# A change to a kernel

A Trainium2 kernel in raw Bass. Each change is traced through the code before it is run; then its result is given, and at the end why.

## The inputs

From the reference program:

~~~python
kernel_name = 'mk_adj_resnorm_d1_adj_r2_b193d0'
_drawn_inputs = setup_inputs
def setup_inputs(seed: int=0):
    np.random.seed(seed)
    _w = jnp.asarray
    def _rec_inputs():
        import jax
        import jax.numpy as jnp
        _gk = jax.random.key(seed)
        x = 7.22e-05 + 1 * jax.random.normal(jax.random.fold_in(_gk, 1), (128, 64, 512), jnp.float32)
        _w = (1.0 + jnp.arange(64, dtype=jnp.float32)) ** (-0.5)
        _w = _w / _w.mean()
        _pij = jnp.clip(0.125 * _w[:, None] * _w[None, :], 0.0, 1.0)
        _a = jax.random.uniform(jax.random.fold_in(_gk, 2), (128, 64, 64)) < _pij
        _a = jnp.logical_or(_a, jnp.eye(64, dtype=bool))
        adj = _a.astype(jnp.int32)
        return (x, adj)
    x, adj = _rec_inputs()
    def _L0_gnn_setup():
        import jax, jax.numpy as jnp
        import numpy as np
        import math
        D_MODEL = 512
        N_HEADS = 16
        D_HEAD = D_MODEL // N_HEADS
        B, S = (4, 1024)
        key = jax.random.key(seed)
        ks = jax.random.split(key, 10)
        x = jax.random.normal(ks[0], (B, S, D_MODEL), dtype=jnp.float32)
        mask = jax.random.randint(ks[1], (B, S, S), 0, 2, dtype=jnp.int32)
        eye = jnp.eye(S, dtype=jnp.int32)[None]
        mask = jnp.maximum(mask, eye)
        std = 1.0 / math.sqrt(D_MODEL)
        Wq = jax.random.normal(ks[2], (D_MODEL, D_MODEL), dtype=jnp.float32) * std
        Wk = jax.random.normal(ks[3], (D_MODEL, D_MODEL), dtype=jnp.float32) * std
        Wv = jax.random.normal(ks[4], (D_MODEL, D_MODEL), dtype=jnp.float32) * std
        Wo = jax.random.normal(ks[5], (D_MODEL, D_MODEL), dtype=jnp.float32) * std
        bq = jnp.zeros((D_MODEL,), dtype=jnp.float32)
        bk = jnp.zeros((D_MODEL,), dtype=jnp.float32)
        bv = jnp.zeros((D_MODEL,), dtype=jnp.float32)
        bo = jnp.zeros((D_MODEL,), dtype=jnp.float32)
        return {'x': x, 'mask': mask, 'Wq': Wq, 'bq': bq, 'Wk': Wk, 'bk': bk, 'Wv': Wv, 'bv': bv, 'Wo': Wo, 'bo': bo}
    _L0_gnn_all = _L0_gnn_setup()
    _L0_gnn_in = {k: v for k, v in _L0_gnn_all.items() if k in ('Wq', 'bq', 'Wk', 'bk', 'Wv', 'bv', 'Wo', 'bo')}
    del _L0_gnn_all
    return {'x': x, 'adj': adj, 'L0_gnn_Wq': _L0_gnn_in['Wq'], 'L0_gnn_bq': _L0_gnn_in['bq'], 'L0_gnn_Wk': _L0_gnn_in['Wk'], 'L0_gnn_bk': _L0_gnn_in['bk'], 'L0_gnn_Wv': _L0_gnn_in['Wv'], 'L0_gnn_bv': _L0_gnn_in['bv'], 'L0_gnn_Wo': _L0_gnn_in['Wo'], 'L0_gnn_bo': _L0_gnn_in['bo']}
def setup_inputs(seed=0):
    import zlib
    import numpy as np
    out = dict(_drawn_inputs(seed))
    spreads = {'L0_gnn_bq': (0.0, 0.1),
     'L0_gnn_bk': (0.0, 0.1),
     'L0_gnn_bv': (0.0, 0.1),
     'L0_gnn_bo': (0.0, 0.1)}
    factors = {}
    for name, (base, spread) in spreads.items():
        noise = np.random.default_rng([zlib.crc32(name.encode()), seed]).standard_normal(out[name].shape)
        drawn = base * np.exp(spread * noise) if base else spread * noise
        out[name] = jnp.asarray(drawn.astype(out[name].dtype))
    for name, factor in factors.items():
        out[name] = (out[name] * factor).astype(out[name].dtype)
    return out
~~~

## The kernel

This version passes the check below.

~~~python
import concourse.bass as bass
from concourse import mybir
from contextlib import ExitStack
def graph_attention_layernorm(nc, xT, x, adj, Wq, bq, Wk, bk, Wv, bv, Wo, bo, out):
    F32 = mybir.dt.float32
    F32R = mybir.dt.float32r
    I32 = mybir.dt.int32
    ALU = mybir.AluOpType
    ACT = mybir.ActivationFunctionType
    AX = mybir.AxisListType
    BATCHES, NODES, D = x.shape
    HEADS = 16
    DH = D // HEADS
    P = 128
    CH = D // P
    HC = P // DH
    PAIRS = BATCHES // 2
    GP = 4
    GN = GP * P
    SCALE = float(DH) ** -0.5
    NEG = -1.0e30
    EPS = 1e-5
    V_LAG, S_LAG, T_LAG, O_LAG = 3, 4, 5, 6
    AHEAD = 4
    STEPS = PAIRS + O_LAG
    TURN = 8
    LOOP_END = PAIRS - TURN
    xT_v = xT.rearrange("(c p) n -> p c n", p=P)
    x_v = x.rearrange("b n d -> (b n) d")
    out_v = out.rearrange("b n d -> (b n) d")
    adj_v = adj.rearrange("(t b) q k -> (b q) t k", b=2)
    ctx = ExitStack()
    with ctx:
        def sb(name, shape, dt=F32):
            return ctx.enter_context(nc.sbuf_tensor(name, shape, dt))
        def pb(name, shape):
            return ctx.enter_context(nc.psum_tensor(name, shape, F32))
        def sem(name):
            return ctx.enter_context(nc.semaphore(name))
        w_hi = {n: sb(f"w{n}_hi", [P, CH, D], F32R) for n in "qkvo"}
        w_lo = {n: sb(f"w{n}_lo", [P, CH, D], F32R) for n in "qkvo"}
        w_stage = sb("w_stage", [P, 2, CH, D])
        x_raw = sb("x_raw", [P, 2, CH, P])
        x_hi = sb("x_hi", [P, 2, CH, GN], F32R)
        x_lo = sb("x_lo", [P, 2, CH, GN], F32R)
        qT = sb("qT", [P, 2, CH, GN])
        kT = sb("kT", [P, 2, CH, GN])
        v_sb = sb("v_sb", [P, 2, D])
        k_diag = sb("k_diag", [P, 2, CH, 2, HC, NODES])
        scores = sb("scores", [P, 2, HEADS, NODES])
        probsT = sb("probsT", [P, HEADS, 2, NODES])
        oT = sb("oT", [P, CH, 2, NODES])
        oT_hi = sb("oT_hi", [P, CH, P], F32R)
        oT_lo = sb("oT_lo", [P, CH, P], F32R)
        resid = sb("resid", [P, 2, D])
        bo_rows = sb("bo_rows", [P, D])
        bq_col = sb("bq_col", [P, CH])
        bk_col = sb("bk_col", [P, CH])
        bv_col = sb("bv_col", [P, CH])
        adj_sb = sb("adj_sb", [P, GP, NODES], I32)
        no_edge = sb("no_edge", [P, GP, NODES])
        row_max = sb("row_max", [P, 2, HEADS])
        row_sum = sb("row_sum", [P, 2, HEADS])
        row_inv = sb("row_inv", [P, 2, HEADS])
        stats = sb("stats", [P, nc.vector.BN_STATS_DIM])
        mean_var = sb("mean_var", [P, 2, 2])
        var_eps = sb("var_eps", [P, 1])
        rstd = sb("rstd", [P, 2])
        minus_half = sb("minus_half", [P, 1])
        ps_v = pb("ps_v", [P, D])
        ps_qk = [pb(f"ps_qk{i}", [P, GN]) for i in range(2)]
        ps_out = pb("ps_out", [P, D])
        ps_scores = pb("ps_scores", [P, HEADS, NODES])
        ps_oT = pb("ps_oT", [P, CH, 2, NODES])
        x_first_in = [sem(f"x_first_in{c}") for c in range(CH)]
        wq_in = [sem(f"wq_in{c}") for c in range(CH)]
        weights_in = {n: sem(f"weights_in_{n}") for n in "kvo"}
        biases_in = sem("biases_in")
        bo_in = sem("bo_in")
        x_raw_in = [sem(f"x_raw_in{i}") for i in range(2)]
        adj_in = sem("adj_in")
        resid_in = [sem(f"resid_in{i}") for i in range(2)]
        stored = [sem(f"stored{i}") for i in range(2)]
        half_ready = sem("half_ready")
        k_diag_zero = sem("k_diag_zero")
        probsT_zero = sem("probsT_zero")
        w_hi_ready = sem("w_hi_ready")
        w_vo_hi_ready = sem("w_vo_hi_ready")
        w_lo_ready = sem("w_lo_ready")
        x_hi_ready = sem("x_hi_ready")
        x_lo_ready = sem("x_lo_ready")
        v_done = sem("v_done")
        v_ready = sem("v_ready")
        qk_done = [sem(f"qk{i}_done") for i in range(2)]
        qk_out = [sem(f"qk{i}_out") for i in range(2)]
        k_diag_ready = sem("k_diag_ready")
        scores_done = sem("scores_done")
        no_edge_ready = sem("no_edge_ready")
        scores_masked = sem("scores_masked")
        max_ready = sem("max_ready")
        shifted = sem("shifted")
        exp_ready = sem("exp_ready")
        sum_ready = sem("sum_ready")
        inv_ready = sem("inv_ready")
        probs_ready = sem("probs_ready")
        probsT_ready = sem("probsT_ready")
        attended = sem("attended")
        oT_ready = sem("oT_ready")
        oT_hi_ready = sem("oT_hi_ready")
        oT_lo_ready = sem("oT_lo_ready")
        projected = sem("projected")
        resid_biased = sem("resid_biased")
        y_ready = sem("y_ready")
        stats_ready = sem("stats_ready")
        mean_var_ready = sem("mean_var_ready")
        var_eps_ready = sem("var_eps_ready")
        rstd_ready = sem("rstd_ready")
        normed = sem("normed")
        waits_passed = {e: sem(f"waits_passed{i}") for i, e in enumerate((nc.gpsimd, nc.vector))}
        block = ctx.enter_context(nc.Block())
        def steps(engine, step):
            for s in range(TURN):
                step(s, s)
            with engine.Fori(1, LOOP_END // TURN) as turn:
                for j in range(TURN):
                    step(turn * TURN + j, TURN + j)
            for s in range(LOOP_END, STEPS):
                step(s, s)
        def has_pair(r, lag):
            return 0 <= r - lag < PAIRS
        def wait(engine, semaphore, value):
            if not isinstance(value, int) or value > 0:
                engine.wait_ge(semaphore, value)
        def wait_apart(engine, semaphore, value):
            wait(engine, semaphore, value)
            if not isinstance(value, int):
                engine.sem_inc(waits_passed[engine], 1)
        def qk_chunk(r, i):
            u = 2 * (r % GP) + i
            return "qk"[u // CH], u % CH
        x_first = scores[:].rearrange("p a h k -> p (a h k)").rearrange("p (c n) -> p c n", n=GN)
        staged = {"q": qT[:, 1], "k": kT[:, 1], "v": w_stage[:, 0], "o": w_stage[:, 1]}
        @block.sync
        def _(sp):
            def load_x(s, r):
                sp.dma_start(x_raw[:, r % 2], xT_v[:, :, bass.ds(s * P, P)]).then_inc(x_raw_in[r % 2], 16)
            for c in range(CH):
                sp.dma_start(x_first[:, c, :], xT_v[:, c, 0:GN]).then_inc(x_first_in[c], 16)
                sp.dma_start(staged["q"][:, c, :], Wq[c * P:(c + 1) * P, :]).then_inc(wq_in[c], 16)
            sp.dma_start(staged["k"], Wk.rearrange("(c p) n -> p c n", p=P)).then_inc(weights_in["k"], 16)
            for n, w in (("v", Wv), ("o", Wo)):
                sp.dma_start(staged[n], w.rearrange("(c p) n -> p c n", p=P)).then_inc(weights_in[n], 16)
            for t in range(AHEAD, AHEAD + 2):
                load_x(t, t)
            sp.dma_start(adj_sb[:], adj_v[:, 0:GP, :]).then_inc(adj_in, 16)
            sp.dma_start(bo_rows[:], bo.partition_broadcast(P)).then_inc(bo_in, 16)
            for i in range(2):
                sp.dma_start(resid[:, i, :], x_v[i * P:(i + 1) * P, :]).then_inc(resid_in[i], 16)
            def step(s, r):
                if r % GP == 0 and has_pair(r, S_LAG) and r < PAIRS:
                    sp.wait_ge(scores_masked, s - S_LAG + 1)
                    sp.dma_start(adj_sb[:], adj_v[:, bass.ds(s, GP), :]).then_inc(adj_in, 16)
                if r + AHEAD + 2 < PAIRS:
                    sp.wait_ge(x_lo_ready, s + AHEAD + 1)
                    load_x(s + AHEAD + 2, r)
                if has_pair(r, O_LAG):
                    par = r % 2
                    sp.wait_ge(normed, s - O_LAG + 1)
                    sp.dma_start(out_v[bass.ds((s - O_LAG) * P, P), :],
                                 resid[:, par, :]).then_inc(stored[par], 16)
                    if has_pair(r + 2, O_LAG):
                        sp.wait_ge(stored[par], (s - O_LAG - par) * 8 + 16)
                        sp.dma_start(resid[:, par, :],
                                     x_v[bass.ds((s - O_LAG + 2) * P, P), :]).then_inc(resid_in[par], 16)
            steps(sp, step)
            for i in range(2):
                sp.wait_ge(stored[i], 16 * (PAIRS // 2))
        @block.gpsimd
        def _(pool):
            with nc.allow_non_contiguous_dma("three biases of 512 values, one per partition and chunk"):
                for col, b in ((bq_col, bq), (bk_col, bk), (bv_col, bv)):
                    pool.dma_start(col[:], b.rearrange("(c p) -> p c", p=P)).then_inc(biases_in, 16)
            nc.gpsimd.memset(minus_half[:], -0.5).then_inc(half_ready, 1)
            for c in range(CH):
                pool.wait_ge(x_hi_ready, c + 1)
                nc.gpsimd.tensor_tensor(x_lo[:, 0, c, :], x_first[:, c, :], x_hi[:, 0, c, :].bitcast(F32),
                                        ALU.subtract).then_inc(x_lo_ready, 1)
            nc.gpsimd.memset(k_diag[:], 0.0).then_inc(k_diag_zero, 1)
            nc.gpsimd.memset(probsT[:], 0.0).then_inc(probsT_zero, 1)
            pool.wait_ge(bo_in, 16)
            pool.wait_ge(half_ready, 1)
            def step(s, r):
                par = r % 2
                if has_pair(r, O_LAG):
                    pool.wait_ge(oT_hi_ready, s - O_LAG + 1)
                    nc.gpsimd.tensor_tensor(oT_lo[:], oT[:].rearrange("p c b q -> p c (b q)"),
                                            oT_hi[:].bitcast(F32), ALU.subtract).then_inc(oT_lo_ready, 1)
                if r + AHEAD < PAIRS:
                    gpar, n = (r // GP + 1) % 2, slice(r % GP * P, (r % GP + 1) * P)
                    pool.wait_ge(x_hi_ready, s + AHEAD + 1)
                    nc.gpsimd.tensor_tensor(x_lo[:, gpar, :, n], x_raw[:, par], x_hi[:, gpar, :, n].bitcast(F32),
                                            ALU.subtract).then_inc(x_lo_ready, 1)
                if has_pair(r, O_LAG):
                    pool.wait_ge(resid_in[par], (s - O_LAG - par) * 8 + 16)
                    nc.gpsimd.tensor_tensor(resid[:, par, :], resid[:, par, :], bo_rows[:],
                                            ALU.add).then_inc(resid_biased, 1)
                if has_pair(r, S_LAG):
                    pool.wait_ge(max_ready, s - S_LAG + 1)
                    nc.gpsimd.tensor_tensor(scores[:, par], scores[:, par],
                                            row_max[:, par, :].unsqueeze(2).to_broadcast([P, HEADS, NODES]),
                                            ALU.subtract).then_inc(shifted, 1)
                if has_pair(r, O_LAG):
                    pool.wait_ge(var_eps_ready, s - O_LAG + 1)
                    nc.gpsimd.tensor_tensor(rstd[:, par:par + 1], var_eps[:], minus_half[:],
                                            ALU.pow).then_inc(rstd_ready, 1)
                if has_pair(r, S_LAG):
                    pool.wait_ge(inv_ready, s - S_LAG + 1)
                    nc.gpsimd.tensor_tensor(scores[:, par], scores[:, par],
                                            row_inv[:, par, :].unsqueeze(2).to_broadcast([P, HEADS, NODES]),
                                            ALU.mult).then_inc(probs_ready, 1)
            steps(pool, step)
        @block.scalar
        def _(act):
            for c in range(CH):
                act.wait_ge(x_first_in[c], 16)
                nc.scalar.copy(x_hi[:, 0, c, :], x_first[:, c, :]).then_inc(x_hi_ready, 1)
                act.wait_ge(wq_in[c], 16)
                nc.scalar.copy(w_hi["q"][:, c, :], staged["q"][:, c, :]).then_inc(w_hi_ready, 1)
            act.wait_ge(biases_in, 48)
            def qk_to_sbuf(s, r, i):
                gpar = (r // GP) % 2
                kind, m = qk_chunk(r, i)
                dst, bias = (qT, bq_col) if kind == "q" else (kT, bk_col)
                act.wait_ge(qk_done[i], s + 1)
                nc.scalar.activation(dst[:, gpar, m, :], ps_qk[i][:], ACT.Identity,
                                     bias=bias[:, m:m + 1]).then_inc(qk_out[i], 1)
            def spread_keys(s, r):
                par, gpar, j = r % 2, ((r - S_LAG) // GP) % 2, r % GP
                if j == 0:
                    act.wait_ge(qk_out[1], s)
                if r == S_LAG:
                    act.wait_ge(k_diag_zero, 1)
                wait(act, scores_done, s - S_LAG - 1)
                for h in range(HC):
                    q = slice(h * DH, (h + 1) * DH)
                    last = nc.scalar.copy(
                        k_diag[q, par, :, :, h, :],
                        kT[q, gpar, :, j * P:(j + 1) * P].rearrange("p c (b k) -> p c b k", b=2))
                last.then_inc(k_diag_ready, 1)
            def step(s, r):
                par = r % 2
                if r == 1:
                    act.wait_ge(weights_in["k"], 16)
                    for c in range(CH):
                        nc.scalar.copy(w_hi["k"][:, c, :], staged["k"][:, c, :]).then_inc(w_hi_ready, 1)
                if has_pair(r, S_LAG):
                    act.wait_ge(v_done, s - S_LAG + 1)
                    wait(act, attended, s - S_LAG - 1)
                    nc.scalar.copy(v_sb[:, par, :], ps_v[:]).then_inc(v_ready, 1)
                if has_pair(r, O_LAG):
                    act.wait_ge(oT_ready, s - O_LAG + 1)
                    nc.scalar.copy(oT_hi[:], oT[:].rearrange("p c b q -> p c (b q)")).then_inc(oT_hi_ready, 1)
                if r + AHEAD < PAIRS:
                    gpar, n = (r // GP + 1) % 2, slice(r % GP * P, (r % GP + 1) * P)
                    act.wait_ge(x_raw_in[par], (s - par) * 8 + 16)
                    nc.scalar.copy(x_hi[:, gpar, :, n], x_raw[:, par]).then_inc(x_hi_ready, 1)
                if has_pair(r + 1, S_LAG) and (r + 1) % GP != 0:
                    spread_keys(s + 1, r + 1)
                if r < PAIRS:
                    qk_to_sbuf(s, r, 0)
                if has_pair(r, S_LAG):
                    act.wait_ge(shifted, s - S_LAG + 1)
                    nc.scalar.activation(scores[:, par], scores[:, par], ACT.Exp, scale=SCALE).then_inc(exp_ready, 1)
                if r < PAIRS:
                    qk_to_sbuf(s, r, 1)
                if has_pair(r + 1, S_LAG) and (r + 1) % GP == 0:
                    spread_keys(s + 1, r + 1)
            steps(act, step)
        @block.vector
        def _(dve):
            for i, n in enumerate("qkvo"):
                if n == "k":
                    dve.wait_ge(weights_in["k"], 16)
                if n in "vo":
                    dve.wait_ge(weights_in[n], 16)
                    for c in range(CH):
                        nc.vector.tensor_copy(w_hi[n][:, c, :], staged[n][:, c, :]).then_inc(w_vo_hi_ready, 1)
                for c in range(CH):
                    if n in "qk":
                        dve.wait_ge(w_hi_ready, CH * i + c + 1)
                    else:
                        dve.wait_ge(w_vo_hi_ready, CH * (i - 2) + c + 1)
                    nc.vector.tensor_tensor(w_lo[n][:, c, :], staged[n][:, c, :], w_hi[n][:, c, :].bitcast(F32),
                                            ALU.subtract).then_inc(w_lo_ready, 1)
            dve.wait_ge(biases_in, 48)
            def step(s, r):
                par = r % 2
                if has_pair(r, O_LAG):
                    dve.wait_ge(attended, s - O_LAG + 1)
                    nc.vector.tensor_tensor(oT[:], ps_oT[:],
                                            bv_col[:].unsqueeze(2).unsqueeze(3).to_broadcast([P, CH, 2, NODES]),
                                            ALU.add).then_inc(oT_ready, 1)
                if has_pair(r, S_LAG):
                    j = r % GP
                    if j == 0:
                        dve.wait_ge(adj_in, (s - S_LAG) * 4 + 16)
                        nc.vector.tensor_scalar(no_edge[:], adj_sb[:], 0, NEG, ALU.is_equal,
                                                ALU.mult).then_inc(no_edge_ready, 1)
                        dve.wait_ge(no_edge_ready, s // GP)
                    dve.wait_ge(scores_done, s - S_LAG + 1)
                    nc.vector.tensor_tensor(scores[:, par], ps_scores[:],
                                            no_edge[:, j:j + 1, :].to_broadcast([P, HEADS, NODES]),
                                            ALU.add).then_inc(scores_masked, 1)
                    dve.wait_ge(scores_masked, s - S_LAG + 1)
                    nc.vector.reduce_max(row_max[:, par, :], scores[:, par], AX.X).then_inc(max_ready, 1)
                if has_pair(r, T_LAG):
                    if r == T_LAG:
                        dve.wait_ge(probsT_zero, 1)
                    dve.wait_ge(probs_ready, s - T_LAG + 1)
                    for b in range(2):
                        for qh in range(2):
                            for kh in range(2):
                                src, dst = b * NODES + qh * DH, b * NODES + kh * DH
                                last = nc.vector.transpose(
                                    probsT[dst:dst + DH, :, b, qh * DH:(qh + 1) * DH],
                                    scores[src:src + DH, 1 - par, :, kh * DH:(kh + 1) * DH])
                    last.then_inc(probsT_ready, 1)
                if has_pair(r, O_LAG):
                    dve.wait_ge(projected, s - O_LAG + 1)
                    dve.wait_ge(resid_biased, s - O_LAG + 1)
                    nc.vector.tensor_tensor(resid[:, par, :], ps_out[:], resid[:, par, :],
                                            ALU.add).then_inc(y_ready, 1)
                    dve.wait_ge(y_ready, s - O_LAG + 1)
                    nc.vector.bn_stats(stats[:], resid[:, par, :]).then_inc(stats_ready, 1)
                    wait_apart(dve, stats_ready, s - O_LAG + 1)
                    nc.vector.bn_aggr(mean_var[:, par, :], stats[:]).then_inc(mean_var_ready, 1)
                    dve.wait_ge(mean_var_ready, s - O_LAG + 1)
                    nc.vector.tensor_scalar(var_eps[:], mean_var[:, par, 1:2], EPS, None,
                                            ALU.add).then_inc(var_eps_ready, 1)
                if has_pair(r, S_LAG):
                    dve.wait_ge(exp_ready, s - S_LAG + 1)
                    nc.vector.reduce_sum(row_sum[:, par, :], scores[:, par], AX.X).then_inc(sum_ready, 1)
                    dve.wait_ge(sum_ready, s - S_LAG + 1)
                    nc.vector.reciprocal(row_inv[:, par, :], row_sum[:, par, :]).then_inc(inv_ready, 1)
                if has_pair(r, O_LAG):
                    dve.wait_ge(rstd_ready, s - O_LAG + 1)
                    nc.vector.tensor_scalar(resid[:, par, :], resid[:, par, :], mean_var[:, par, 0:1],
                                            rstd[:, par:par + 1], ALU.subtract, ALU.mult).then_inc(normed, 1)
            steps(dve, step)
        @block.tensor
        def _(pe):
            def split_matmuls(dst, lhs, rhs, ready=lambda c: None):
                for c in range(CH):
                    ready(c)
                    (l_hi, l_lo), (r_hi, r_lo) = lhs(c), rhs(c)
                    nc.tensor.matmul(dst, l_hi, r_hi, start=(c == 0), stop=False)
                    nc.tensor.matmul(dst, l_hi, r_lo, start=False, stop=False)
                    last = nc.tensor.matmul(dst, l_lo, r_hi, start=False, stop=(c == CH - 1))
                return last
            def project_qk(s, r, i):
                gpar = (r // GP) % 2
                kind, m = qk_chunk(r, i)
                cols = slice(m * P, (m + 1) * P)
                def ready(c):
                    if kind == "q" and r < GP:
                        pe.wait_ge(w_lo_ready, c + 1)
                        pe.wait_ge(x_lo_ready, c + 1)
                    if kind == "k" and r < GP:
                        pe.wait_ge(w_lo_ready, CH + c + 1)
                split_matmuls(ps_qk[i][:], lambda c: (w_hi[kind][:, c, cols], w_lo[kind][:, c, cols]),
                              lambda c: (x_hi[:, gpar, c, :], x_lo[:, gpar, c, :]), ready).then_inc(qk_done[i], 1)
            def step(s, r):
                par = r % 2
                if has_pair(r, S_LAG):
                    gpar, j = ((r - S_LAG) // GP) % 2, r % GP
                    pe.wait_ge(k_diag_ready, s - S_LAG + 1)
                    wait(pe, scores_masked, s - S_LAG)
                    for c in range(CH):
                        for b in range(2):
                            n0 = j * P + b * NODES
                            last = nc.tensor.matmul(
                                ps_scores[b * NODES:(b + 1) * NODES, c * HC:(c + 1) * HC, :],
                                qT[:, gpar, c, n0:n0 + NODES], k_diag[:, par, c, b, :, :], start=True, stop=True)
                    last.then_inc(scores_done, 1)
                def project_out():
                    if r == O_LAG:
                        pe.wait_ge(w_lo_ready, 4 * CH)
                    pe.wait_ge(oT_lo_ready, s - O_LAG + 1)
                    wait(pe, y_ready, s - O_LAG)
                    split_matmuls(ps_out[:], lambda c: (oT_hi[:, c, :], oT_lo[:, c, :]),
                                  lambda c: (w_hi["o"][:, c, :], w_lo["o"][:, c, :])).then_inc(projected, 1)
                for i in range(2):
                    if r < PAIRS:
                        if i == 0 and r and r % GP == 0:
                            pe.wait_ge(x_lo_ready, s + GP)
                        wait(pe, qk_out[i], s)
                        project_qk(s, r, i)
                    if i == 0 and has_pair(r, O_LAG):
                        project_out()
                if has_pair(r, V_LAG):
                    gpar, j = ((r - V_LAG) // GP) % 2, (r - V_LAG) % GP
                    if r == V_LAG:
                        pe.wait_ge(w_lo_ready, 3 * CH)
                    wait(pe, v_ready, s - V_LAG)
                    n = slice(j * P, (j + 1) * P)
                    split_matmuls(ps_v[:], lambda c: (x_hi[:, gpar, c, n], x_lo[:, gpar, c, n]),
                                  lambda c: (w_hi["v"][:, c, :], w_lo["v"][:, c, :])).then_inc(v_done, 1)
                if has_pair(r, T_LAG):
                    pe.wait_ge(probsT_ready, s - T_LAG + 1)
                    pe.wait_ge(v_ready, s - T_LAG + 1)
                    wait(pe, oT_ready, s - T_LAG)
                    for h in range(HEADS):
                        quad, c = h % HC, h // HC
                        last = nc.tensor.matmul(ps_oT[quad * DH:(quad + 1) * DH, c, :, :],
                                                v_sb[:, 1 - par, h * DH:(h + 1) * DH], probsT[:, h, :, :],
                                                start=True, stop=True)
                    last.then_inc(attended, 1)
            steps(pe, step)
_INS = ["x", "adj", "L0_gnn_Wq", "L0_gnn_bq", "L0_gnn_Wk", "L0_gnn_bk",
        "L0_gnn_Wv", "L0_gnn_bv", "L0_gnn_Wo", "L0_gnn_bo"]
def kernel(**inputs):
    import numpy as np
    import concourse.bacc as bacc
    from concourse.bass_utils import run_bass_kernel_spmd
    nc = bacc.Bacc("TRN2", target_bir_lowering=False, num_devices=1)
    x = np.asarray(inputs["x"])
    arrays = {"in_xT": np.ascontiguousarray(x.reshape(-1, x.shape[-1]).T)}
    for name in _INS:
        arrays[f"in_{name}"] = np.ascontiguousarray(inputs[name])
    aps = [nc.dram_tensor(k, a.shape, mybir.dt.from_np(a.dtype), kind="ExternalInput").ap()
           for k, a in arrays.items()]
    out = nc.dram_tensor("out", x.shape, mybir.dt.float32, kind="ExternalOutput").ap()
    graph_attention_layernorm(nc, *aps, out)
    r = run_bass_kernel_spmd(nc, [arrays], core_ids=[0])
    return r.results[0]["out"]
~~~

## The check

Each version is built for the chip and then run in the instruction-level simulator with its race detector on. The run must end, and the outputs must be finite and agree with the reference within bounds. A version can fail by a data race, a semaphore race, a deadlock, NaN or inf, wrong values, a read of memory that it has not written, or a refusal by the build. The simulator fills memory that was never written with NaN and refuses most reads of bytes that still belong to an earlier tile. The race detector takes semaphore waits and drains, with what follows from them, as order. Queue order serves between TensorE's matmuls and transposes, except in the row-tile case below; on another engine it does not order a compute instruction's write after an earlier compute instruction's read, whatever the distance. It also counts as data races, when nothing orders them, two engines on one PSUM bank and 32-partition quadrant, reads included; two matmuls from different row tiles of one tiling mode into one bank and quadrant; and two Pool instructions in which different Q7 cores both read or both write the same 16 partitions, the cores being counted from each operand's start partition. A wait on an engine's compute instruction covers its earlier compute instructions. Most reads of SBUF or PSUM bytes last written under another tensor's name are refused, padding included.

## Change 1, to the kernel above

~~~diff
--- before.py
+++ after.py
@@ -25,6 +25,7 @@
     STEPS = PAIRS + O_LAG
     TURN = 8
     LOOP_END = PAIRS - TURN
+    HALVES = ((0, CH // 2), (CH // 2, CH))
     xT_v = xT.rearrange("(c p) n -> p c n", p=P)
     x_v = x.rearrange("b n d -> (b n) d")
     out_v = out.rearrange("b n d -> (b n) d")
@@ -108,6 +109,9 @@
         oT_ready = sem("oT_ready")
         oT_hi_ready = sem("oT_hi_ready")
         oT_lo_ready = sem("oT_lo_ready")
+        oT_part_ready = sem("oT_part_ready")
+        oT_hi_part_ready = sem("oT_hi_part_ready")
+        oT_lo_part_ready = sem("oT_lo_part_ready")
         projected = sem("projected")
         resid_biased = sem("resid_biased")
         y_ready = sem("y_ready")
@@ -147,13 +151,16 @@
             for c in range(CH):
                 sp.dma_start(x_first[:, c, :], xT_v[:, c, 0:GN]).then_inc(x_first_in[c], 16)
                 sp.dma_start(staged["q"][:, c, :], Wq[c * P:(c + 1) * P, :]).then_inc(wq_in[c], 16)
+            with nc.allow_non_contiguous_dma("three biases of 512 values, one per partition and chunk"):
+                for col, b in ((bq_col, bq), (bk_col, bk), (bv_col, bv)):
+                    sp.dma_start(col[:], b.rearrange("(c p) -> p c", p=P)).then_inc(biases_in, 16)
+            for t in range(AHEAD, AHEAD + 2):
+                load_x(t, t)
             sp.dma_start(staged["k"], Wk.rearrange("(c p) n -> p c n", p=P)).then_inc(weights_in["k"], 16)
+            sp.dma_start(bo_rows[:], bo.partition_broadcast(P)).then_inc(bo_in, 16)
             for n, w in (("v", Wv), ("o", Wo)):
                 sp.dma_start(staged[n], w.rearrange("(c p) n -> p c n", p=P)).then_inc(weights_in[n], 16)
-            for t in range(AHEAD, AHEAD + 2):
-                load_x(t, t)
             sp.dma_start(adj_sb[:], adj_v[:, 0:GP, :]).then_inc(adj_in, 16)
-            sp.dma_start(bo_rows[:], bo.partition_broadcast(P)).then_inc(bo_in, 16)
             for i in range(2):
                 sp.dma_start(resid[:, i, :], x_v[i * P:(i + 1) * P, :]).then_inc(resid_in[i], 16)
             def step(s, r):
@@ -177,9 +184,6 @@
                 sp.wait_ge(stored[i], 16 * (PAIRS // 2))
         @block.gpsimd
         def _(pool):
-            with nc.allow_non_contiguous_dma("three biases of 512 values, one per partition and chunk"):
-                for col, b in ((bq_col, bq), (bk_col, bk), (bv_col, bv)):
-                    pool.dma_start(col[:], b.rearrange("(c p) -> p c", p=P)).then_inc(biases_in, 16)
             nc.gpsimd.memset(minus_half[:], -0.5).then_inc(half_ready, 1)
             for c in range(CH):
                 pool.wait_ge(x_hi_ready, c + 1)
@@ -191,7 +195,13 @@
             pool.wait_ge(half_ready, 1)
             def step(s, r):
                 par = r % 2
-                if has_pair(r, O_LAG):
+                if r >= PAIRS:
+                    for i, (c0, c1) in enumerate(HALVES):
+                        pool.wait_ge(oT_hi_part_ready, 2 * (s - PAIRS) + i + 1)
+                        nc.gpsimd.tensor_tensor(oT_lo[:, c0:c1], oT[:, c0:c1].rearrange("p c b q -> p c (b q)"),
+                                                oT_hi[:, c0:c1].bitcast(F32),
+                                                ALU.subtract).then_inc(oT_lo_part_ready, 1)
+                elif has_pair(r, O_LAG):
                     pool.wait_ge(oT_hi_ready, s - O_LAG + 1)
                     nc.gpsimd.tensor_tensor(oT_lo[:], oT[:].rearrange("p c b q -> p c (b q)"),
                                             oT_hi[:].bitcast(F32), ALU.subtract).then_inc(oT_lo_ready, 1)
@@ -253,11 +263,20 @@
                     act.wait_ge(weights_in["k"], 16)
                     for c in range(CH):
                         nc.scalar.copy(w_hi["k"][:, c, :], staged["k"][:, c, :]).then_inc(w_hi_ready, 1)
+                if r >= PAIRS:
+                    act.wait_ge(attended, s - O_LAG + 1)
+                    for i, (c0, c1) in enumerate(HALVES):
+                        for c in range(c0, c1):
+                            last = nc.scalar.activation(oT[:, c], ps_oT[:, c], ACT.Identity, bias=bv_col[:, c:c + 1])
+                        last.then_inc(oT_part_ready, 1)
+                        act.wait_ge(oT_part_ready, 2 * (s - PAIRS) + i + 1)
+                        nc.scalar.copy(oT_hi[:, c0:c1], oT[:, c0:c1].rearrange("p c b q -> p c (b q)")
+                                       ).then_inc(oT_hi_part_ready, 1)
                 if has_pair(r, S_LAG):
                     act.wait_ge(v_done, s - S_LAG + 1)
                     wait(act, attended, s - S_LAG - 1)
                     nc.scalar.copy(v_sb[:, par, :], ps_v[:]).then_inc(v_ready, 1)
-                if has_pair(r, O_LAG):
+                if r < PAIRS and has_pair(r, O_LAG):
                     act.wait_ge(oT_ready, s - O_LAG + 1)
                     nc.scalar.copy(oT_hi[:], oT[:].rearrange("p c b q -> p c (b q)")).then_inc(oT_hi_ready, 1)
                 if r + AHEAD < PAIRS:
@@ -295,7 +314,7 @@
             dve.wait_ge(biases_in, 48)
             def step(s, r):
                 par = r % 2
-                if has_pair(r, O_LAG):
+                if r < PAIRS and has_pair(r, O_LAG):
                     dve.wait_ge(attended, s - O_LAG + 1)
                     nc.vector.tensor_tensor(oT[:], ps_oT[:],
                                             bv_col[:].unsqueeze(2).unsqueeze(3).to_broadcast([P, CH, 2, NODES]),
@@ -325,6 +344,11 @@
                                     probsT[dst:dst + DH, :, b, qh * DH:(qh + 1) * DH],
                                     scores[src:src + DH, 1 - par, :, kh * DH:(kh + 1) * DH])
                     last.then_inc(probsT_ready, 1)
+                if has_pair(r, S_LAG):
+                    dve.wait_ge(exp_ready, s - S_LAG + 1)
+                    nc.vector.reduce_sum(row_sum[:, par, :], scores[:, par], AX.X).then_inc(sum_ready, 1)
+                    dve.wait_ge(sum_ready, s - S_LAG + 1)
+                    nc.vector.reciprocal(row_inv[:, par, :], row_sum[:, par, :]).then_inc(inv_ready, 1)
                 if has_pair(r, O_LAG):
                     dve.wait_ge(projected, s - O_LAG + 1)
                     dve.wait_ge(resid_biased, s - O_LAG + 1)
@@ -337,11 +361,6 @@
                     dve.wait_ge(mean_var_ready, s - O_LAG + 1)
                     nc.vector.tensor_scalar(var_eps[:], mean_var[:, par, 1:2], EPS, None,
                                             ALU.add).then_inc(var_eps_ready, 1)
-                if has_pair(r, S_LAG):
-                    dve.wait_ge(exp_ready, s - S_LAG + 1)
-                    nc.vector.reduce_sum(row_sum[:, par, :], scores[:, par], AX.X).then_inc(sum_ready, 1)
-                    dve.wait_ge(sum_ready, s - S_LAG + 1)
-                    nc.vector.reciprocal(row_inv[:, par, :], row_sum[:, par, :]).then_inc(inv_ready, 1)
                 if has_pair(r, O_LAG):
                     dve.wait_ge(rstd_ready, s - O_LAG + 1)
                     nc.vector.tensor_scalar(resid[:, par, :], resid[:, par, :], mean_var[:, par, 0:1],
@@ -383,21 +402,17 @@
                                 qT[:, gpar, c, n0:n0 + NODES], k_diag[:, par, c, b, :, :], start=True, stop=True)
                     last.then_inc(scores_done, 1)
                 def project_out():
+                    def ready(c):
+                        if r < PAIRS and c == 0:
+                            pe.wait_ge(oT_lo_ready, s - O_LAG + 1)
+                        if r >= PAIRS and c * 2 % CH == 0:
+                            pe.wait_ge(oT_lo_part_ready, 2 * (s - PAIRS) + c * 2 // CH + 1)
                     if r == O_LAG:
                         pe.wait_ge(w_lo_ready, 4 * CH)
-                    pe.wait_ge(oT_lo_ready, s - O_LAG + 1)
                     wait(pe, y_ready, s - O_LAG)
                     split_matmuls(ps_out[:], lambda c: (oT_hi[:, c, :], oT_lo[:, c, :]),
-                                  lambda c: (w_hi["o"][:, c, :], w_lo["o"][:, c, :])).then_inc(projected, 1)
-                for i in range(2):
-                    if r < PAIRS:
-                        if i == 0 and r and r % GP == 0:
-                            pe.wait_ge(x_lo_ready, s + GP)
-                        wait(pe, qk_out[i], s)
-                        project_qk(s, r, i)
-                    if i == 0 and has_pair(r, O_LAG):
-                        project_out()
-                if has_pair(r, V_LAG):
+                                  lambda c: (w_hi["o"][:, c, :], w_lo["o"][:, c, :]), ready).then_inc(projected, 1)
+                def project_v():
                     gpar, j = ((r - V_LAG) // GP) % 2, (r - V_LAG) % GP
                     if r == V_LAG:
                         pe.wait_ge(w_lo_ready, 3 * CH)
@@ -405,10 +420,27 @@
                     n = slice(j * P, (j + 1) * P)
                     split_matmuls(ps_v[:], lambda c: (x_hi[:, gpar, c, n], x_lo[:, gpar, c, n]),
                                   lambda c: (w_hi["v"][:, c, :], w_lo["v"][:, c, :])).then_inc(v_done, 1)
+                if r < PAIRS:
+                    if r and r % GP == 0:
+                        pe.wait_ge(x_lo_ready, s + GP)
+                    wait(pe, qk_out[0], s)
+                    project_qk(s, r, 0)
+                elif has_pair(r, V_LAG):
+                    project_v()
+                if has_pair(r, O_LAG):
+                    project_out()
+                if r < PAIRS:
+                    wait(pe, qk_out[1], s)
+                    project_qk(s, r, 1)
+                    if has_pair(r, V_LAG):
+                        project_v()
                 if has_pair(r, T_LAG):
                     pe.wait_ge(probsT_ready, s - T_LAG + 1)
                     pe.wait_ge(v_ready, s - T_LAG + 1)
-                    wait(pe, oT_ready, s - T_LAG)
+                    if r < PAIRS:
+                        wait(pe, oT_ready, s - T_LAG)
+                    else:
+                        pe.wait_ge(oT_part_ready, 2 * (s - PAIRS + 1))
                     for h in range(HEADS):
                         quad, c = h % HC, h // HC
                         last = nc.tensor.matmul(ps_oT[quad * DH:(quad + 1) * DH, c, :, :],
~~~

### Trace

1. The hunks in order.
 - `HALVES` is ((0,2),(2,4)), since CH = 4.
 - Three semaphores are new: oT_part_ready, oT_hi_part_ready and oT_lo_part_ready.
 - Sync: the bias loads move here from Pool, and the x_raw and bo loads move earlier.
 - Pool: oT_lo is made in halves for r >= PAIRS.
 - Scalar: for r >= PAIRS it adds bv to ps_oT, writes oT, and rounds into oT_hi by halves. The old oT_hi copy keeps r < PAIRS.
 - Vector: the oT add keeps r < PAIRS, together with its `attended` wait. reduce_sum and reciprocal move ahead of the layernorm part.
 - Tensor: project_out waits per chunk. In the tail project_v goes ahead of project_out, and the ps_oT wait becomes one on oT_part_ready.

2. Constants: BATCHES = 128, PAIRS = 64, STEPS = 70, LOOP_END = 56. The loop passes r = 8..15, so the tail branches run only in the unrolled steps 64..69, with s = r. There O_LAG covers r up to 69, T_LAG up to 68, S_LAG up to 67 and V_LAG up to 66.

3. Sync loads. Does any moved load hit bytes in use? x_raw, bo_rows and the bias columns have no earlier writer. `biases_in` still takes three increments of 16, and both waits are for 48, the sum, so no partial mix meets them. The bias loads sit under `allow_non_contiguous_dma` and are plain fp32 copies, which the Sync queue may issue: 512 four-byte runs, far below 65,535 per engine. The staging buffers are unchanged.

4. Scalar tail at s = 64. `act.wait_ge(attended, 59)` means pair 58 is in ps_oT, written at Tensor step 63. Half 0 takes two activations with `bias=bv_col[:, c:c + 1]`, a [128,1] fp32 operand, already covered by the biases_in wait. oT_part_ready becomes 1; the wait is 2*0+0+1 = 1. Half 1: 2 and 2. At s = 69: 11 and 12. The counts match, and the semaphore wait closes the read-after-write on oT.

5. May Scalar overwrite oT and oT_hi at step s? Their last readers are Pool's oT_lo of step s-1 and project_out of step s-1. Tensor step s-1 waits for oT_lo (oT_lo_ready >= 58 at step 63, oT_lo_part_ready in the tail) before project_out, and issues the attention matmuls after that. `attended` sits on the last of those, and matmuls complete in order, so one wait covers both readers. Scalar's own earlier read of oT lies on the same chain through Pool. Closed by `act.wait_ge(attended, s - O_LAG + 1)`.

6. Pool tail: wait oT_hi_part_ready 2(s-64)+i+1, which is 1,2 at 64 and 11,12 at 69. The oT_lo rewrite comes after Tensor's read by the same chain. Shapes are [128,2,128] on both sides, and SBUF only.

7. Tensor project_out in the tail: `c * 2 % CH == 0` holds at c = 0 and 2, giving waits 2(s-64)+1 and +2. Chunks 0,1 lie in half 0 and 2,3 in half 1. For r < PAIRS the wait falls at c = 0 with the old value.

8. ps_oT, one 2 KiB bank: at step s Tensor rewrites it for pair s-5, after Scalar has read pair s-6 in step s. `pe.wait_ge(oT_part_ready, 2 * (s - PAIRS + 1))` is 2 at s = 64 and 10 at s = 68, i.e. both halves. At step 63 the wait is oT_ready >= 58, Vector's last add, of pair 57. No collision here.

9. Can project_v ahead of project_out deadlock? At s = 64 it waits v_ready >= 61, from Scalar's step 64 copy of pair 60. Scalar before that needs attended 59 and v_done 61, both from Tensor step 63. Main steps keep the old order qk0, out, qk1, v. No cycle.

10. Vector's moved block: exp_ready at step s needs Pool's `shifted`, which needs max_ready, set earlier in Vector's step. Scalar before its exp waits for qk_done[0] of step s, which Tensor issues before project_out. Pool then waits var_eps_ready before inv_ready, and Vector issues both without needing Pool in between. row_inv[par] is reused two steps later, after the probs_ready wait before the transposes. Clean.

11. The removed block on Vector's side took `dve.wait_ge(attended, s - O_LAG + 1)` with it in the tail. What else did that wait cover? probsT is a single buffer: `probsT = sb("probsT", [P, HEADS, 2, NODES])`. At step s Vector transposes pair s-5 into it, while Tensor reads pair s-6 from it in the attention matmuls at the end of step s-1, which raise attended to s-5. The old wait asked for exactly s-5. Is there a substitute?

12. Steps 64..67: before its transposes Vector still runs `dve.wait_ge(scores_done, s - S_LAG + 1)`. That counts Tensor's score matmuls of step s, issued after the attention of step s-1; matmuls complete in order. At s = 67 it is scores_done >= 64, set after the attention for pair 61. These steps stay ordered.

13. Step 68: has_pair(68, 4) asks for pair 64, which is false, so no scores_done wait. has_pair(68, 5) is pair 63, so the transposes run. The only wait before them is `dve.wait_ge(probs_ready, 64)`. The reader to be passed is the attention for pair 62, at the end of Tensor step 67 (attended = 63).

14. Does probs_ready = 64 imply that indirectly? It comes from Pool step 67, which passed oT_hi_part_ready 8, resid_in, max_ready, var_eps_ready and inv_ready. oT_hi_part_ready 8 comes from Scalar step 67, which waited attended >= 62 only, pair 61. Scalar first waits attended 63 in its step 68. exp_ready 64 is also Scalar step 67.

15. Vector's own waits in step 67: projected >= 62. Tensor issues project_out at step 67 before the attention of pair 62, so that wait covers nothing after it. rstd_ready 62 comes from Pool and depends on var_eps. In the end nothing between Tensor's reads of probsT for pair 62 and Vector's writes for pair 63 is an edge. The Vector layernorm of step 67 probably lasts long enough in time, but time is not an order.

16. At step 69 there are no transposes. resid, mean_var and ps_out keep their waits: Tensor's y_ready >= s-6 is still before project_out.

17. Forecast: the counts and chains of the new oT path hold, and no deadlock or unwritten read was found. The one fault is the write after read on probsT at step 68: Vector's transposes of pair 63 against the attention matmuls of pair 62. It lacks an edge on every schedule, so the race detector should report it. Values would probably still be right in the simulator's timing.

Verdict before the run: it fails with a data race (chance of passing: 4 in 100).

### Result

The version failed with a data race.

~~~text
RaceCondition: Single-core race (core 0)
WRITE(probsT) without proper synchronization with prior op READ(probsT) which is PE instruction #4553, but this WRITE is only synchronized with PE instructions through #4552.
Prior Instruction I-4104 :  PE Matmult wait:S[oT_part_ready]>=8 out=[dt.float32@ps_oT_set:[[512, 32], [1, 128]]] in=[dt.float32@probsT_set:[[2048, 128], [1, 128]], dt.float32@v_sb_set:[[1024, 128], [1, 32]]] start_tensor_calc=True stop_tensor_calc=True tile_size=(128, 32) tile_position=(0, 0) 
Current Instruction I-2077 : DVE StreamTranspose wait:S[probs_ready]>=64 out=[dt.float32@probsT_set:[[2048, 32], [128, 16], [1, 32]]] in=[dt.float32@scores_set+1024:[[2048, 32], [64, 16], [1, 32]]] 
~~~

## Trying a fix

Steps 11 and 13 to 15 found this: `probs_ready` 64 is Vector's wait at step 68, and `oT_part_ready` 8 marks Tensor's step 67 attention, #4553. The transposes need `attended` 63 there; `s - T_LAG` restores that edge directly before them.

~~~diff
--- before.py
+++ after.py
@@ -336,4 +336,6 @@
                     if r == T_LAG:
                         dve.wait_ge(probsT_zero, 1)
+                    if r >= PAIRS:
+                        dve.wait_ge(attended, s - T_LAG)
                     dve.wait_ge(probs_ready, s - T_LAG + 1)
                     for b in range(2):
~~~

At step 68 the wait asks for `attended` 63, raised by the last attention matmul of pair 62, so every read of `probsT` precedes the transposes. Tensor step 67 needs only `probsT_ready` 63, `v_ready` 63 and `oT_part_ready` 8, none of which depends on Vector's step 68, so no cycle arises. At steps 64 to 67 the wait repeats known order. The remaining risk is another race that the first one hid; the other tail buffers appear chained. Chance of passing: 92 in 100.

The patched version passed the check.

The run confirms that the new wait closes the reported race, and the check finds no other in this version; the patched version was not run on a chip. It cures the fault, giving up only the unsafe overlap at step 68. In the forecast, "needs only" is false: Tensor step 67 also waits for `k_diag_ready` 64, `scores_masked` 63, `y_ready` 61 and `oT_lo_part_ready` 7 and 8. None needs Vector's step 68.

## Why change 1 failed

Before the change, Vector's `dve.wait_ge(attended, s - O_LAG + 1)` protected the transposes in each step from 6 to 68; the change put it under `r < PAIRS`. A buffer may be rewritten only when the write is ordered after the last reads of its old contents; where the readers are on another engine, a wait must give that order, directly or through a chain. The rule comes from the code's semaphores and the message; the Trainium skill's architecture page says engines run in parallel, synchronise only by semaphores, and calls unsynced concurrent access to the same memory a real hazard. A chip could therefore overwrite `probsT` under Tensor; not run.

The trace in hindsight. The forecast was right, and by the real cause. Steps 11 to 15 decided it.

Step 10 is false in "Vector issues both without needing Pool in between": between the reciprocal and `var_eps` stands `dve.wait_ge(resid_biased, s - O_LAG + 1)`, a Pool increment. It is issued ahead of `shifted` in the same Pool step, so the conclusion of no cycle holds.

The patched version, which differs only by the added wait, settles the doubts over the oT halves, the moved loads and the order of `project_v` for the check. That values would probably still be right without the wait is not shown by either run.

To carry over. When a wait is taken off an engine, list every later access that it also ordered, on that engine and on those that wait for its later increments. Then test each in every step where the wait is gone, above all in the last pipeline steps, where a neighbouring wait that covered it may no longer be issued.
